# Lower bounds on the two sigmoid arguments in the layer 1 epilogue, with the vector engine's chain semaphore recounted

A Trainium2 kernel in raw Bass, reviewed for correctness before it was run.

## The reference

~~~python
import numpy as np
import jax
import jax.numpy as jnp
def _softmax(x, axis=-1):
    return jax.nn.softmax(x, axis=axis)
def _gelu(x):
    return jax.nn.gelu(x, approximate=True)
def _silu(x):
    return jax.nn.silu(x)
def _sigmoid(x):
    return jax.nn.sigmoid(x)
def _layernorm(x, axis=-1, eps=1e-05):
    m = jnp.mean(x, axis=axis, keepdims=True)
    v = jnp.var(x, axis=axis, keepdims=True)
    return (x - m) / jnp.sqrt(v + eps)
def _scatter_add(tgt, idx, src, axis=0):
    return tgt.at[idx].add(src)
def _segment_sum(src, seg, n):
    return jax.ops.segment_sum(src, seg, n)
kernel_name = 'mk_adj_preln_d4_adj_r2_abf3d5'
def setup_inputs(seed: int=0):
    np.random.seed(seed)
    _w = jnp.asarray
    def _rec_inputs():
        import jax
        import jax.numpy as jnp
        _gk = jax.random.key(seed)
        x = -0.0002928 + 1 * jax.random.normal(jax.random.fold_in(_gk, 1), (3327, 256), jnp.float32)
        _w = (1.0 + jnp.arange(3327, dtype=jnp.float32)) ** (-0.5)
        _w = _w / _w.mean()
        _pij = jnp.clip(0.00240457 * _w[:, None] * _w[None, :], 0.0, 1.0)
        _a = jax.random.uniform(jax.random.fold_in(_gk, 2), (3327, 3327)) < _pij
        _a = jnp.logical_or(_a, jnp.swapaxes(_a, -1, -2))
        _a = jnp.logical_or(_a, jnp.eye(3327, dtype=bool))
        _af = _a.astype(jnp.float32)
        _af = _af * jax.random.uniform(jax.random.fold_in(_gk, 3), (3327, 3327), jnp.float32, 0.05, 5.41998)
        adj = _af
        return (x, adj)
    x, adj = _rec_inputs()
    def _L0_gnn_setup():
        import jax, jax.numpy as jnp
        import numpy as np
        N = 4096
        D = 256
        EPS = 1e-12
        key = jax.random.key(seed)
        k1, k2 = jax.random.split(key)
        cur = jax.random.normal(k1, (N, D), dtype=jnp.float32)
        incidence_m = jax.random.normal(k2, (N, N), dtype=jnp.float32)
        return {'cur': cur, 'incidence_m': incidence_m}
    _L0_gnn_all = _L0_gnn_setup()
    _L0_gnn_in = {k: v for k, v in _L0_gnn_all.items() if k in ()}
    del _L0_gnn_all
    def _L1_gnn_setup():
        import jax, jax.numpy as jnp
        import numpy as np
        N = 3072
        D_IN = 256
        D_OUT = 256
        DENSITY = 0.005
        key = jax.random.key(seed)
        ks = jax.random.split(key, 12)
        x = jax.random.normal(ks[0], (N, D_IN), dtype=jnp.float32)
        adj_a = (jax.random.uniform(ks[1], (N, N)) < DENSITY).astype(jnp.float32)
        adj_b = (jax.random.uniform(ks[2], (N, N)) < DENSITY).astype(jnp.float32)
        W_sa = jax.random.normal(ks[3], (D_IN, D_OUT), dtype=jnp.float32) * (1.414 / np.sqrt(D_IN + D_OUT))
        a_sa = jax.random.normal(ks[4], (1, 2 * D_OUT), dtype=jnp.float32) * (1.414 / np.sqrt(1 + 2 * D_OUT))
        stdv = 1.0 / np.sqrt(D_OUT)
        W_gcnb = jax.random.uniform(ks[5], (D_IN, D_OUT), minval=-stdv, maxval=stdv, dtype=jnp.float32)
        b_gcnb = jax.random.uniform(ks[6], (D_OUT,), minval=-stdv, maxval=stdv, dtype=jnp.float32)
        s = 1.0 / np.sqrt(2 * D_IN)
        Wa = jax.random.uniform(ks[7], (1, 2 * D_IN), minval=-s, maxval=s, dtype=jnp.float32)
        ba = jax.random.uniform(ks[8], (1,), minval=-s, maxval=s, dtype=jnp.float32)
        Wb = jax.random.uniform(ks[9], (1, 2 * D_IN), minval=-s, maxval=s, dtype=jnp.float32)
        bb = jax.random.uniform(ks[10], (1,), minval=-s, maxval=s, dtype=jnp.float32)
        return {'x': x, 'adj_a': adj_a, 'adj_b': adj_b, 'W_sa': W_sa, 'a_sa': a_sa, 'W_gcnb': W_gcnb, 'b_gcnb': b_gcnb, 'Wa': Wa, 'ba': ba, 'Wb': Wb, 'bb': bb}
    _L1_gnn_all = _L1_gnn_setup()
    _L1_gnn_in = {k: v for k, v in _L1_gnn_all.items() if k in ('W_sa', 'a_sa', 'W_gcnb', 'b_gcnb', 'Wa', 'ba', 'Wb', 'bb')}
    del _L1_gnn_all
    def _L2_gnn_setup():
        import jax, jax.numpy as jnp
        import numpy as np
        N = 4096
        D = 256
        key = jax.random.key(seed)
        ks = jax.random.split(key, 6)
        s = 1.0 / np.sqrt(D)
        return {'x': jax.random.normal(ks[0], (N, D), jnp.float32), 'spatial_encoding': jax.random.normal(ks[1], (N, N), jnp.float32), 'edge_encoding': jax.random.normal(ks[2], (N, N), jnp.float32), 'Wq': jax.random.normal(ks[3], (D, D), jnp.float32) * s, 'bq': jnp.zeros((D,), jnp.float32), 'Wk': jax.random.normal(ks[4], (D, D), jnp.float32) * s, 'bk': jnp.zeros((D,), jnp.float32), 'Wv': jax.random.normal(ks[5], (D, D), jnp.float32) * s, 'bv': jnp.zeros((D,), jnp.float32)}
    _L2_gnn_all = _L2_gnn_setup()
    _L2_gnn_in = {k: v for k, v in _L2_gnn_all.items() if k in ('Wq', 'bq', 'Wk', 'bk', 'Wv', 'bv')}
    del _L2_gnn_all
    def _L3_gnn_setup():
        import jax, jax.numpy as jnp
        import numpy as np
        N = 4096
        D = 256
        L = 2
        NEG_SLOPE = 0.01
        def _gat_layer(x, W, adj):
            proj = x @ W
            Wh, Ws = jnp.split(proj, 2, axis=-1)
            scores = Wh @ Ws.T
            a = jax.nn.softmax(scores, axis=-1) * adj
            out = a @ Wh
            out = out + x
            return jax.nn.leaky_relu(out, NEG_SLOPE)
        key = jax.random.key(seed)
        k1, k2, k3 = jax.random.split(key, 3)
        inputs = jax.random.normal(k1, (N, D), dtype=jnp.float32)
        adj = jax.random.randint(k2, (N, N), 0, 2).astype(jnp.float32)
        W_stack = jax.random.normal(k3, (L, D, 2 * D), dtype=jnp.float32) * (1.0 / np.sqrt(D))
        return {'inputs': inputs, 'adj': adj, 'W_stack': W_stack}
    _L3_gnn_all = _L3_gnn_setup()
    _L3_gnn_in = {k: v for k, v in _L3_gnn_all.items() if k in ('W_stack',)}
    del _L3_gnn_all
    return {'x': x, 'adj': adj, 'L1_gnn_W_sa': _L1_gnn_in['W_sa'], 'L1_gnn_a_sa': _L1_gnn_in['a_sa'], 'L1_gnn_W_gcnb': _L1_gnn_in['W_gcnb'], 'L1_gnn_b_gcnb': _L1_gnn_in['b_gcnb'], 'L1_gnn_Wa': _L1_gnn_in['Wa'], 'L1_gnn_ba': _L1_gnn_in['ba'], 'L1_gnn_Wb': _L1_gnn_in['Wb'], 'L1_gnn_bb': _L1_gnn_in['bb'], 'L2_gnn_Wq': _L2_gnn_in['Wq'], 'L2_gnn_bq': _L2_gnn_in['bq'], 'L2_gnn_Wk': _L2_gnn_in['Wk'], 'L2_gnn_bk': _L2_gnn_in['bk'], 'L2_gnn_Wv': _L2_gnn_in['Wv'], 'L2_gnn_bv': _L2_gnn_in['bv'], 'L3_gnn_W_stack': _L3_gnn_in['W_stack']}
def reference(x, adj, L1_gnn_W_sa, L1_gnn_a_sa, L1_gnn_W_gcnb, L1_gnn_b_gcnb, L1_gnn_Wa, L1_gnn_ba, L1_gnn_Wb, L1_gnn_bb, L2_gnn_Wq, L2_gnn_bq, L2_gnn_Wk, L2_gnn_bk, L2_gnn_Wv, L2_gnn_bv, L3_gnn_W_stack):
    import jax
    import jax.numpy as jnp
    def _L0_gnn_ref(cur, incidence_m):
        import jax, jax.numpy as jnp
        import numpy as np
        N = 4096
        D = 256
        EPS = 1e-12
        mask = incidence_m > 0
        head = jax.lax.stop_gradient(mask.astype(incidence_m.dtype))
        head = head / jnp.maximum(jnp.sqrt(jnp.sum(head * head, axis=-1, keepdims=True)), EPS)
        inc = incidence_m + head
        edge_fea = inc @ cur
        edge_degree = jnp.sum(inc, axis=-1, keepdims=True)
        return edge_fea / edge_degree
    def _L1_gnn_ref(x, adj_a, adj_b, W_sa, a_sa, W_gcnb, b_gcnb, Wa, ba, Wb, bb):
        import jax, jax.numpy as jnp
        import numpy as np
        N = 3072
        D_IN = 256
        D_OUT = 256
        DENSITY = 0.005
        type_sum_a = adj_a @ x
        type_sum_b = adj_b @ x
        attn_a = jax.nn.sigmoid(jnp.concatenate([type_sum_a, x], axis=1) @ Wa.T + ba)
        attn_b = jax.nn.sigmoid(jnp.concatenate([type_sum_b, x], axis=1) @ Wb.T + bb)
        h = x @ W_sa
        Hd = h.shape[1]
        s_left = h @ a_sa[0, :Hd]
        s_right = h @ a_sa[0, Hd:]
        scores = s_left[:, None] + s_right[None, :]
        e = jnp.where(adj_a != 0, jnp.exp(-jax.nn.leaky_relu(scores, 0.01)), 0.0)
        attn = e / (jnp.sum(e, axis=1, keepdims=True) + 1e-05)
        x_a = attn @ h
        x_b = adj_b @ (x @ W_gcnb) + b_gcnb
        return jax.nn.sigmoid(attn_a * x_a + attn_b * x_b)
    def _L2_gnn_ref(x, spatial_encoding, edge_encoding, Wq, bq, Wk, bk, Wv, bv):
        import jax, jax.numpy as jnp
        import numpy as np
        N = 4096
        D = 256
        q = x @ Wq.T + bq
        k = x @ Wk.T + bk
        v = x @ Wv.T + bv
        scale = 1.0 / jnp.sqrt(jnp.asarray(q.shape[-1], q.dtype))
        a = q @ k.T * scale + spatial_encoding + edge_encoding
        attn = jax.nn.softmax(a, axis=-1)
        return attn @ v
    def _L3_gnn_ref(inputs, adj, W_stack):
        import jax, jax.numpy as jnp
        import numpy as np
        N = 4096
        D = 256
        L = 2
        NEG_SLOPE = 0.01
        def _gat_layer(x, W, adj):
            proj = x @ W
            Wh, Ws = jnp.split(proj, 2, axis=-1)
            scores = Wh @ Ws.T
            a = jax.nn.softmax(scores, axis=-1) * adj
            out = a @ Wh
            out = out + x
            return jax.nn.leaky_relu(out, NEG_SLOPE)
        x = inputs
        for l in range(W_stack.shape[0]):
            x = _gat_layer(x, W_stack[l], adj)
        return x
    h = jnp.maximum(_layernorm(x, axis=-1), 0.0)
    x = x + _L0_gnn_ref(h, adj)
    h = jnp.maximum(_layernorm(x, axis=-1), 0.0)
    x = x + _L1_gnn_ref(h, adj, adj, L1_gnn_W_sa, L1_gnn_a_sa, L1_gnn_W_gcnb, L1_gnn_b_gcnb, L1_gnn_Wa, L1_gnn_ba, L1_gnn_Wb, L1_gnn_bb)
    h = jnp.maximum(_layernorm(x, axis=-1), 0.0)
    x = x + _L2_gnn_ref(h, adj, adj, L2_gnn_Wq, L2_gnn_bq, L2_gnn_Wk, L2_gnn_bk, L2_gnn_Wv, L2_gnn_bv)
    h = jnp.maximum(_layernorm(x, axis=-1), 0.0)
    x = x + _L3_gnn_ref(h, adj, L3_gnn_W_stack)
    return x
_drawn_inputs = setup_inputs
def setup_inputs(seed=0):
    import zlib
    import numpy as np
    out = dict(_drawn_inputs(seed))
    spreads = {'L2_gnn_bq': (0.0, 0.781), 'L2_gnn_bk': (0.0, 2.0), 'L2_gnn_bv': (0.0, 0.1)}
    factors = {'L1_gnn_W_sa': 4.031, 'L1_gnn_a_sa': 8.0, 'L1_gnn_b_gcnb': 43.302}
    for name, (base, spread) in spreads.items():
        noise = np.random.default_rng([zlib.crc32(name.encode()), seed]).standard_normal(out[name].shape)
        drawn = base * np.exp(spread * noise) if base else spread * noise
        out[name] = jnp.asarray(drawn.astype(out[name].dtype))
    for name, factor in factors.items():
        out[name] = (out[name] * factor).astype(out[name].dtype)
    return out
~~~

## The kernel before

This version produced NaN or inf:

~~~text
NonfiniteError: dt.float32@stat0_set:[[40, 128], [1, 2]]_acted has 5 nonfinite elements, 1.953125%
~~~

Parts that the change does not touch are left out, as marked.

~~~python
from contextlib import ExitStack
from types import SimpleNamespace
import concourse.bass as bass
from concourse import mybir
P = 128
D = 256
DC = D // P
N = 3327
NB = -(-N // P)
NP = NB * P
CW = 512
NCH = -(-NP // CW)
GSTEPS = 2 * NCH
LN_EPS = 1e-5
LOW = -3.0e38
F32 = mybir.dt.float32
F32R = mybir.dt.float32r
ALU = mybir.AluOpType
ACT = mybir.ActivationFunctionType
AX = mybir.AxisListType
SCORES_AT = [(0, 1), (2, 3), (4,), (5,), (6,), (), ()]
assert [c for cs in SCORES_AT for c in cs] == list(range(NCH))
def width(c):
    return min(CW, NP - c * CW)
def live(c):
    return min(CW, N - c * CW)
def cols(c, w):
    return slice(c * CW, c * CW + w)
def wait_past(engine, semaphore, value):
    if isinstance(value, int) and value <= 0:
        return
    engine.wait_ge(semaphore, value)
def blocks(engine, slot):
    pairs = NB // 2
    for k in range(2):
        slot(0, k)
    with engine.Fori(1, pairs - 1) as half:
        for k in range(2):
            slot(half, k)
    for k in range(2):
        slot(pairs - 1, k)
def following(half, k):
    return (half, 1) if k == 0 else (half + 1, 0)
def is_last(half, k):
    return isinstance(half, int) and 2 * half + k == NB - 1
def graph_layers(nc, x, adj, eye, w_sa, a_sa, w_gcnb, b_gcnb, gate_w, gate_b, w_q, w_k, w_v, b_q, b_k,
                 b_v, w_stack, out):
    with ExitStack() as ctx:
        def sb(name, shape, dt=F32):
            return ctx.enter_context(nc.sbuf_tensor(name, shape, dt))
        def sem(name):
            return ctx.enter_context(nc.semaphore(name))
        def sems(name):
            return [sem(f"{name}{k}") for k in range(2)]
        ps = ctx.enter_context(nc.psum_tensor("ps", [P, 8, CW], F32))
        score_ps = [ps[:, k, :] for k in range(2)]
        turn_ps = [ps[:, 2 + k, :] for k in range(2)]
        sum_ps = [ps[:, 4 + k, :] for k in range(2)]
        small_ps = ps[:, 6, 0:D]
        turned_h_ps = ps[:, 7, 0:D]
        mix_ps = ps[:, 7, :]
        prep_a_ps = [ps[:, 6, 0:D], ps[:, 0, 0:D]]
        prep_b_ps = [ps[:, 7, :], ps[:, 1, :]]
        values = sb("values", [P, NB, 2, D], F32R)
        keys = sb("keys", [P, DC, 2, NP], F32R)
        values2 = keys[:].rearrange("p a b n -> p (a b n)").rearrange("p (j s d) -> p j s d", s=2, d=D)
        row_in = [sb(f"row_in{k}", [P, NP]) for k in range(2)]
        row = [sb(f"row{k}", [P, NP]) for k in range(2)]
        s_right = sb("s_right", [P, NP])
        s_left = sb("s_left", [P, NB, 2])
        turned_hi = [sb(f"turned_hi{k}", [P, CW], F32R) for k in range(2)]
        turned_lo = [sb(f"turned_lo{k}", [P, CW], F32R) for k in range(2)]
        query_hi = [sb(f"query_hi{k}", [P, DC, P], F32R) for k in range(2)]
        query_lo = [sb(f"query_lo{k}", [P, DC, P], F32R) for k in range(2)]
        weights = sb("weights", [P, DC, 3 * D])
        ident = sb("ident", [P, P])
        ht_in = [sb(f"ht_in{k}", [P, DC, P]) for k in range(2)]
        base = [sb(f"base{k}", [P, D]) for k in range(2)]
        side = [sb(f"side{k}", [P, D]) for k in range(2)]
        side2 = [sb(f"side2{k}", [P, D]) for k in range(2)]
        new_x = [sb(f"new_x{k}", [P, D]) for k in range(2)]
        new_h = [sb(f"new_h{k}", [P, D]) for k in range(2)]
        new_ht = [sb(f"new_ht{k}", [P, DC, P]) for k in range(2)]
        stat = [sb(f"stat{k}", [P, 40]) for k in range(2)]
        part = [sb(f"part{k}", [P, 2, NCH]) for k in range(2)]
        spare = [sb(f"spare{k}", [P, NCH + 1]) for k in range(2)]
        minus_half = sb("minus_half", [P, 1])
        plus_half = sb("plus_half", [P, 1])
        bias_row = sb("bias_row", [P, D])
        bias_col = sb("bias_col", [P, 2, DC])
        gate_cols = sb("gate_cols", [P, 2, 4])
        gate_bias = sb("gate_bias", [P, 2])
        fold = [sb(f"fold{k}", [P, DC, P]) for k in range(2)]
        sa_cols = weights[:, :, 0:D + 1]
        mix_cols = weights[:, :, D + 1:2 * D + 3]
        right_cols = weights[:, :, 2 * D + 3:2 * D + 3 + P]
        def dram(name, shape):
            return nc.dram_tensor(name, shape, F32, kind="Internal").ap()
        x_mid = [dram(f"x_mid{n}", (NB, P, D)) for n in range(4)]
        h_mid = [dram(f"h_mid{n}", (NB, P, D)) for n in range(3)]
        ht_mid = [dram(f"ht_mid{n}", (NB, P, DC, P)) for n in range(4)]
        adj_rows = adj.rearrange("(b p) n -> b p n", p=P)
        def st(k, a, w=1):
            return stat[k][:, a:a + w]
        consts_in = sem("consts_in")
        consts_set = sem("consts_set")
        out_stored = sems("out_stored")
        shared = {name: sem(name) for name in (
            "prep_hi", "prep_lo",
            "side_done", "sums_read")}
        shared.update({name: sems(name) for name in ("adj_in", "base_in", "ht_in")})
        frame = ["ready", "turned", "hi_done", "lo_done", "multiplied",
                 "chain2"]
        normed = ["var", "rstd"]
        features = ["h_done", "h_turned", "h_out"]
        attention = ["wts_in", "prep_mm", "query_mm", "query_hi", "query_lo",
                     "score_mm", "score_out", "top", "exp_done", "chain"]
        own_pairs = [["stored"], ["stored"], ["stored"], ["stored"], ["extra_in"]]
        own = [
            normed + features + ["prep_var", "prep_rstd", "prep_h", "prep_chain", "raw_done", "count_done",
                                 "inverse", "root", "chain"],
            normed + features + ["wts_in", "wts_set", "prep_mm", "prep_chain", "raw_done", "arg_done",
                                 "exp_done", "left_here", "ts_done", "ts_turned", "ts_out", "mix_mm", "gate_arg",
                                 "gate_exp", "sig_arg", "sig_exp"],
            normed + features + attention + ["prep_fold", "query_fold"],
            features + attention,
            ["h_out"] + attention,
        ]
        phases = []
        for n in range(5):
            named = {name: sem(f"{name}_{n}") for name in frame + own[n]}
            named.update({name: sems(f"{name}_{n}_") for name in ["prep_in"] + own_pairs[n]})
            phases.append(SimpleNamespace(**shared, **named, block0=NB * n, half0=NB // 2 * n,
                                          half1=NB // 2 * (n - 1)))
        block = ctx.enter_context(nc.Block())
        def alone(engine):
            engine.wait_ge(consts_in, 16)
        @block.sync
        def _(sp):
            sp.dma_start(ident[:], eye).then_inc(consts_in, 16)
            def at(array, b):
                if isinstance(b, int):
                    return array[b]
                view = array[bass.ds(b, 1)]
                names = " ".join("cde"[:len(array.shape) - 2])
                return view.rearrange(f"o p {names} -> (o p) {names}")
            def prep_loads(n, sources):
                s = phases[n]
                for k in range(2):
                    sp.dma_start(row_in[k][:], adj_rows[k]).then_inc(s.adj_in[k], 16)
                def slot(half, k):
                    wait_past(sp, s.prep_lo, 2 * half + k - 1 + s.block0)
                    for tile, array in sources:
                        sp.dma_start(tile[k][:], at(array, 2 * half + k)).then_inc(s.prep_in[k], 16)
                blocks(sp, slot)
            def layer_loads(n, base_from, ht_from, stores, adj_freed, adj_per, extra_from=None):
                s = phases[n]
                def load_adj(half, k):
# ... lines 159 to 166 left out
                def store(half, k):
                    b = 2 * half + k
                    sp.wait_ge(s.h_out, b + 1)
                    if n == 4:
                        sp.dma_start(at(out, b), new_x[k][:]).then_inc(out_stored[k], 16)
                        return
                    for tile, array in stores:
                        sp.dma_start(at(array, b), tile[k][:]).then_inc(s.stored[k], 16)
                sp.wait_ge(s.prep_lo, NB + s.block0)
                for k in range(2):
                    if ht_from is not None:
                        load_ht(0, k)
                def slot(half, k):
                    b = 2 * half + k
                    wait_past(sp, s.h_out, b - 1)
                    sp.dma_start(base[k][:], at(base_from, b)).then_inc(s.base_in[k], 16)
                    if extra_from is not None:
                        sp.dma_start(side2[k][:], at(extra_from, b)).then_inc(s.extra_in[k], 16)
                    if not (isinstance(half, int) and half == NB // 2 - 1):
                        if ht_from is not None:
                            load_ht(half + 1, k)
                        load_adj(half + 1, k)
# ... lines 189 to 197 left out
            prep_loads(0, [(base, x)])
            layer_loads(0, x, None, [(new_x, x_mid[0]), (new_h, h_mid[0]), (new_ht, ht_mid[0])],
                        lambda s: s.ready, NCH)
            s = phases[1]
# ... lines 202 to 207 left out
            sp.dma_start(gate_cols[:], gate_w).then_inc(s.wts_in, 16)
            sp.dma_start(gate_bias[:], gate_b).then_inc(s.wts_in, 16)
            prep_loads(1, [(base, h_mid[0]), (ht_in, ht_mid[0])])
            layer_loads(1, x_mid[0], ht_mid[0], [(new_x, x_mid[1]), (new_ht, ht_mid[1])],
                        lambda s: s.turned, GSTEPS)
            s = phases[2]
# ... lines 214 to 218 left out
            prep_loads(2, [(ht_in, ht_mid[1])])
            layer_loads(2, x_mid[1], ht_mid[1], [(new_x, x_mid[2]), (new_h, h_mid[1]), (new_ht, ht_mid[2])],
                        lambda s: s.score_out, NCH)
            for n in (3, 4):
# ... lines 223 to 226 left out
                if n == 3:
                    layer_loads(3, h_mid[1], ht_mid[2], [(new_x, h_mid[2]), (new_ht, ht_mid[3])],
                                lambda s: s.ready, NCH)
                else:
# ... lines 231 to 234 left out
        def _(pe):
# ... lines 236 to 255 left out
            def turn_h(s, half, k):
                pe.wait_ge(s.h_done, 2 * half + k + 1)
                src = new_x[k] if s is phases[3] else new_h[k]
                for i in range(DC):
                    mm = pe.transpose(turned_h_ps[:, i * P:(i + 1) * P], src[:, i * P:(i + 1) * P], ident[:])
# ... lines 261 to 321 left out
            def turn_ts(half, k):
                pe.wait_ge(s.ts_done, 2 * half + k + 1)
                for i in range(DC):
                    mm = pe.transpose(small_ps[:, i * P:(i + 1) * P], side2[k][:, i * P:(i + 1) * P], ident[:])
                mm.then_inc(s.ts_turned, 1)
            def mix(half, k):
                pe.wait_ge(s.ts_out, 2 * half + k + 1)
                pe.wait_ge(s.ht_in[k], 16 * (half + 1 + s.half1))
                for i in range(DC):
                    pe.matmul(mix_ps[:, 0:D + 2], fold[k][:, i, :], mix_cols[:, i, :], start=(i == 0), stop=False,
                              skip_group_check=True)
                for i in range(DC):
                    mm = pe.matmul(mix_ps[:, D:D + 2], ht_in[k][:, i, :], gate_cols[:, :, 2 + i], start=False,
                                   stop=(i == DC - 1), skip_group_check=True)
                mm.then_inc(s.mix_mm, 1)
# ... lines 337 to 409 left out
        def _(act):
# ... lines 411 to 498 left out
            def gate_exp(half, k):
                act.wait_ge(s.gate_arg, 2 * half + k + 1)
                act.activation(st(k, 2, 2), st(k, 0, 2), ACT.Exp, scale=-1.0).then_inc(s.gate_exp, 1)
            def sig_exp(half, k):
                act.wait_ge(s.sig_arg, 2 * half + k + 1)
                act.activation(side[k][:], side2[k][:], ACT.Exp, scale=-1.0).then_inc(s.sig_exp, 1)
            def layer1(half, k):
                b = 2 * half + k
# ... lines 507 to 589 left out
        def _(dve):
            nc.vector.memset(minus_half[:], -0.5).then_inc(consts_set, 1)
            nc.vector.memset(plus_half[:], 0.5).then_inc(consts_set, 1)
            def chained(semaphore, before):
                done = [0]
                def link(instruction):
                    done[0] += 1
                    instruction.then_inc(semaphore, 1)
                    dve.wait_ge(semaphore, before + done[0])
                return link
            def lo_part(s, g, c):
                value, j = g
                dve.wait_ge(s.hi_done, value + 1)
                wait_past(dve, s.multiplied, value - 1)
                dve.tensor_tensor(turned_lo[j][:, 0:width(c)], turn_ps[j][:, 0:width(c)],
                                  turned_hi[j][:, 0:width(c)].bitcast(F32), ALU.subtract).then_inc(s.lo_done, 1)
            def previous(half, k):
                return (half, 0) if k == 1 else (half - 1, 1)
            def take_wait(k, column):
                dve.memset(spare[k][:, column:column + 1], 0.0)
            def variance(link, src, k, semaphore):
                link(dve.bn_stats(st(k, 4, 6), src))
                take_wait(k, NCH)
                link(dve.bn_aggr(st(k, 10, 2), st(k, 4, 6)))
                dve.tensor_scalar(st(k, 12), st(k, 11), LN_EPS, None, ALU.add).then_inc(semaphore, 1)
            def relu_norm(link, src, k, rstd_ready, semaphore):
                rstd_ready()
                link(dve.tensor_scalar(new_h[k][:], src, st(k, 10), st(k, 13), ALU.subtract, ALU.mult))
                dve.tensor_scalar(new_h[k][:], new_h[k][:], 0.0, None, ALU.max).then_inc(semaphore, 1)
            s = phases[0]
            def prep0(half, k):
                b = 2 * half + k
                dve.wait_ge(s.prep_in[k], 16 * (half + 1))
                link = chained(s.prep_chain, 3 * b)
                variance(link, base[k][:], k, s.prep_var)
                relu_norm(link, base[k][:], k, lambda: dve.wait_ge(s.prep_rstd, b + 1), s.prep_h)
                dve.wait_ge(s.prep_hi, b + 1 + s.block0)
                dve.tensor_tensor(values[:, bass.ds(b, 1), 1, :].rearrange("p o d -> p (o d)"), new_h[k][:],
                                  values[:, bass.ds(b, 1), 0, :].rearrange("p o d -> p (o d)").bitcast(F32),
                                  ALU.subtract).then_inc(s.prep_lo, 1)
            blocks(dve, prep0)
            def inverse_norm(half, k):
                b = 2 * half + k
                link = chained(s.chain, 2 * b)
                dve.wait_ge(s.count_done, NCH * (b + 1))
                dve.tensor_reduce(st(k, 14), part[k][:, 0, :], AX.X, ALU.add).then_inc(s.inverse, 1)
                dve.wait_ge(s.root, b + 1)
                link(dve.tensor_scalar(st(k, 16), st(k, 15), 1e-12, None, ALU.max))
                link(dve.reciprocal(st(k, 16), st(k, 16)))
            def incidence(half, k, c):
                w = width(c)
                dve.scalar_tensor_tensor(out=row[k][:, cols(c, w)], in0=row[k][:, cols(c, w)], scalar=st(k, 16),
                                         in1=row_in[k][:, cols(c, w)], op0=ALU.mult, op1=ALU.add,
                                         accum_out=part[k][:, 1, c:c + 1]).then_inc(s.ready, 1)
            def epilogue0(half, k):
                b = 2 * half + k
                link = chained(s.chain2, 6 * b)
                link(dve.tensor_reduce(st(k, 17), part[k][:, 1, :], AX.X, ALU.add))
                link(dve.reciprocal(st(k, 18), st(k, 17)))
                dve.wait_ge(s.side_done, b + 1 + s.block0)
                dve.wait_ge(s.base_in[k], 16 * (half + 1 + s.half0))
                wait_stores(s, 3, half, k)
                dve.tensor_tensor(new_x[k][:], sum_ps[k][:, 0:D], side[k][:], ALU.add).then_inc(s.sums_read, 1)
                dve.wait_ge(s.sums_read, b + 1 + s.block0)
                link(dve.scalar_tensor_tensor(out=new_x[k][:], in0=new_x[k][:], scalar=st(k, 18), in1=base[k][:],
                                              op0=ALU.mult, op1=ALU.add))
                variance(link, new_x[k][:], k, s.var)
            def wait_stores(s, stores, half, k):
                wait_past(dve, s.stored[k], 16 * stores * half)
            def epilogue_h(s, half, k, per):
                b = 2 * half + k
                link = chained(s.chain2, per * b + per - 1)
                relu_norm(link, new_x[k][:], k, lambda: dve.wait_ge(s.rstd, b + 1), s.h_done)
            def layer0(half, k):
                b = 2 * half + k
                inverse_norm(half, k)
                incidence(half, k, 0)
                incidence(half, k, 1)
                for c in range(NCH):
                    if c + 2 < NCH:
                        incidence(half, k, c + 2)
                    lo_part(s, (NCH * b + c, (NCH * k + c) % 2), c)
                    if not (isinstance(half, int) and b == 0):
                        if c == 1:
                            epilogue0(*previous(half, k))
                        if c == 3:
                            epilogue_h(s, *previous(half, k), 6)
            end = (NB // 2 - 1, 1)
            blocks(dve, layer0)
            epilogue0(*end)
            epilogue_h(s, *end, 6)
            s = phases[1]
            dve.wait_ge(s.wts_in, 7 * 16)
            link = chained(s.prep_chain, 0)
            for i in range(DC):
                link(dve.tensor_tensor_reduce(row[1][:, 0:D], weights[:, i, 0:D], side[0][:], 1.0, 0.0, ALU.mult,
                                              ALU.add, sa_cols[:, i, D:D + 1]))
                link(dve.tensor_tensor_reduce(row[1][:, 0:D], weights[:, i, 0:D], side[1][:], 1.0, 0.0, ALU.mult,
                                              ALU.add, st(0, 20 + i)))
            link(dve.memset(row[1][:, 0:P], 1.0))
            for i in range(DC):
                link(dve.tensor_scalar(right_cols[:, i, :], row[1][:, 0:P], st(0, 20 + i), None, ALU.mult))
            dve.tensor_copy(mix_cols[:, :, D:D + 2], gate_cols[:, :, 0:DC].rearrange("p g c -> p c g"))\
               .then_inc(s.wts_set, 1)
            def prep1(half, k):
                b = 2 * half + k
                dve.wait_ge(s.prep_hi, b + 1 + s.block0)
                dve.tensor_scalar(s_left[:, bass.ds(b, 1), 0], prep_b_ps[k][:, D:D + 1], 1.0, None, ALU.mult)
                dve.tensor_scalar(s_left[:, bass.ds(b, 1), 1], prep_b_ps[k][:, D:D + 1], -0.01, None, ALU.mult)
                dve.tensor_tensor(values[:, bass.ds(b, 1), 1, :].rearrange("p o d -> p (o d)"), base[k][:],
                                  values[:, bass.ds(b, 1), 0, :].rearrange("p o d -> p (o d)").bitcast(F32),
                                  ALU.subtract)
                dve.tensor_tensor(values2[:, bass.ds(b, 1), 1, :].rearrange("p o d -> p (o d)"),
                                  prep_b_ps[k][:, 0:D],
                                  values2[:, bass.ds(b, 1), 0, :].rearrange("p o d -> p (o d)").bitcast(F32),
                                  ALU.subtract).then_inc(s.prep_lo, 1)
            blocks(dve, prep1)
            def argument(half, k, c):
                b = 2 * half + k
                w = width(c)
                dve.wait_ge(s.raw_done, NCH * b + c + 1)
                dve.scalar_tensor_tensor(out=row[k][:, cols(c, w)], in0=row[k][:, cols(c, w)], scalar=99.0,
                                         in1=s_right[:, cols(c, w)], op0=ALU.mult, op1=ALU.add)\
                   .then_inc(s.arg_done, 1)
            def masked(half, k, c):
                b = 2 * half + k
                w = width(c)
                dve.wait_ge(s.adj_in[k], 16 * (half + 1 + s.half0))
                dve.wait_ge(s.exp_done, NCH * b + c + 1)
                dve.scalar_tensor_tensor(out=row[k][:, cols(c, w)], in0=row_in[k][:, cols(c, w)], scalar=0.0,
                                         in1=row[k][:, cols(c, w)], op0=ALU.not_equal, op1=ALU.mult,
                                         accum_out=part[k][:, 0, c:c + 1]).then_inc(s.ready, 1)
            def left(half, k):
                dve.tensor_scalar(st(k, 26, 2), s_left[:, bass.ds(2 * half + k, 1), :]
                                  .rearrange("p o t -> p (o t)"), 1.0, None, ALU.mult).then_inc(s.left_here, 1)
            dve.wait_ge(s.prep_lo, NB + s.block0)
            left(0, 0)
            for c in range(NCH):
                argument(0, 0, c)
            for c in range(NCH):
                masked(0, 0, c)
            PER1 = 14
            def sums1(half, k):
                b = 2 * half + k
                link = chained(s.chain2, PER1 * b)
                dve.wait_ge(s.side_done, b + 1 + s.block0)
                dve.tensor_tensor(side2[k][:], sum_ps[k][:, 0:D], side[k][:], ALU.add).then_inc(s.ts_done, 1)
                wait_stores(s, 2, half, k)
                dve.tensor_tensor(new_x[k][:], score_ps[k][:, 0:D], new_h[k][:], ALU.add).then_inc(s.sums_read, 1)
                link(dve.tensor_reduce(st(k, 14), part[k][:, 0, :], AX.X, ALU.add))
                link(dve.tensor_scalar(st(k, 15), st(k, 14), 1e-5, None, ALU.add))
                link(dve.reciprocal(st(k, 16), st(k, 15)))
            def gates1(half, k):
                b = 2 * half + k
                dve.wait_ge(s.mix_mm, b + 1)
                dve.tensor_tensor(st(k, 0, 2), mix_ps[:, D:D + 2], gate_bias[:], ALU.add).then_inc(s.gate_arg, 1)
                link = chained(s.chain2, PER1 * b + 3)
                link(dve.tensor_tensor(side2[k][:], mix_ps[:, 0:D], bias_row[:], ALU.add))
            def mixed1(half, k):
                b = 2 * half + k
                link = chained(s.chain2, PER1 * b + 4)
                dve.wait_ge(s.gate_exp, b + 1)
                link(dve.tensor_scalar(st(k, 20, 2), st(k, 2, 2), 1.0, None, ALU.add))
                link(dve.reciprocal(st(k, 22, 2), st(k, 20, 2)))
                link(dve.tensor_tensor(st(k, 24), st(k, 22), st(k, 16), ALU.mult))
                link(dve.tensor_scalar(side2[k][:], side2[k][:], st(k, 23), None, ALU.mult))
                dve.scalar_tensor_tensor(out=side2[k][:], in0=new_x[k][:], scalar=st(k, 24), in1=side2[k][:],
                                         op0=ALU.mult, op1=ALU.add).then_inc(s.sig_arg, 1)
            def result1(half, k):
                b = 2 * half + k
                link = chained(s.chain2, PER1 * b + 8)
                dve.wait_ge(s.sig_exp, b + 1)
                dve.wait_ge(s.base_in[k], 16 * (half + 1 + s.half0))
                link(dve.tensor_scalar(new_x[k][:], side[k][:], 1.0, None, ALU.add))
                link(dve.reciprocal(new_x[k][:], new_x[k][:]))
                link(dve.tensor_tensor(new_x[k][:], new_x[k][:], base[k][:], ALU.add))
                variance(link, new_x[k][:], k, s.var)
            def layer1(half, k):
                b = 2 * half + k
                if not is_last(half, k):
                    left(*following(half, k))
                for g in range(GSTEPS):
                    lo_part(s, (GSTEPS * b + g, g % 2), g % NCH)
                    if not is_last(half, k):
                        if g < NCH:
                            argument(*following(half, k), g)
                        else:
                            masked(*following(half, k), g - NCH)
                    if not (isinstance(half, int) and b == 0):
                        prev = previous(half, k)
                        if g == 1:
                            sums1(*prev)
                        if g == 6:
                            gates1(*prev)
                        if g == 7:
                            mixed1(*prev)
                        if g == 9:
                            result1(*prev)
                        if g == 11:
                            epilogue_h(s, *prev, PER1)
            blocks(dve, layer1)
            sums1(*end)
            gates1(*end)
            mixed1(*end)
            result1(*end)
            epilogue_h(s, *end, PER1)
            for n in (2, 3, 4):
                s = phases[n]
                if n == 2:
                    dve.wait_ge(s.wts_in, 6 * 16)
                    for k in range(2):
                        dve.memset(row[k][:, N:NP], 0.0)
                def prep(half, k):
                    b = 2 * half + k
                    if n == 2:
                        dve.wait_ge(s.prep_mm, b + 1)
                        wait_past(dve, s.prep_hi, b - 1 + s.block0)
                        dve.tensor_tensor(fold[k][:], prep_a_ps[k].rearrange("p (c n) -> p c n", c=DC),
                                          bias_col[:, 1, :, None].broadcast_to((P, DC, P)), ALU.add)
                        dve.tensor_tensor(new_h[k][:], prep_b_ps[k][:, 0:D], bias_row[:], ALU.add)\
                           .then_inc(s.prep_fold, 1)
                        key_src = fold[k][:]
                        value_src = new_h[k][:]
                    else:
                        key_src = prep_a_ps[k].rearrange("p (c n) -> p c n", c=DC)
                        value_src = prep_b_ps[k][:, 0:D]
                    dve.wait_ge(s.prep_hi, b + 1 + s.block0)
                    dve.tensor_tensor(keys[:, :, 1, bass.ds(b * P, P)], key_src,
                                      keys[:, :, 0, bass.ds(b * P, P)].bitcast(F32), ALU.subtract)
                    dve.tensor_tensor(values[:, bass.ds(b, 1), 1, :].rearrange("p o d -> p (o d)"), value_src,
                                      values[:, bass.ds(b, 1), 0, :].rearrange("p o d -> p (o d)").bitcast(F32),
                                      ALU.subtract).then_inc(s.prep_lo, 1)
                blocks(dve, prep)
                def query_fold_part(half, k):
                    b = 2 * half + k
                    dve.wait_ge(s.query_mm, b + 1)
                    dve.tensor_tensor(fold[k][:], small_ps.rearrange("p (c n) -> p c n", c=DC),
                                      bias_col[:, 0, :, None].broadcast_to((P, DC, P)), ALU.add)\
                       .then_inc(s.query_fold, 1)
                def query_lo_part(half, k):
                    b = 2 * half + k
                    dve.wait_ge(s.query_hi, b + 1)
                    if n == 2:
                        dve.scalar_tensor_tensor(out=query_lo[k][:], in0=fold[k][:], scalar=1.0 / 32,
                                                 in1=query_hi[k][:].bitcast(F32), op0=ALU.mult,
                                                 op1=ALU.subtract).then_inc(s.query_lo, 1)
                    else:
                        dve.tensor_tensor(query_lo[k][:], small_ps.rearrange("p (c n) -> p c n", c=DC),
                                          query_hi[k][:].bitcast(F32), ALU.subtract).then_inc(s.query_lo, 1)
                def score_out(half, k, c):
                    b = 2 * half + k
                    j = (NCH * k + c) % 2
                    w = live(c)
                    dve.wait_ge(s.score_mm, NCH * b + c + 1)
                    wait_past(dve, s.turned, NCH * (b - 2) + c + 1)
                    top = part[k][:, 0, c:c + 1]
                    if n == 2:
                        dve.wait_ge(s.adj_in[k], 16 * (half + 1 + s.half0))
                        take_wait(k, c)
                        dve.tensor_tensor_reduce(row[k][:, cols(c, w)], score_ps[j][:, 0:w],
                                                 row_in[k][:, cols(c, w)], 2.0, LOW, ALU.add, ALU.max, top)\
                           .then_inc(s.score_out, 1)
                    else:
                        dve.tensor_scalar(row[k][:, cols(c, w)], score_ps[j][:, 0:w], 1.0, LOW, ALU.mult,
                                          ALU.max, accum_out=top).then_inc(s.score_out, 1)
                def row_top(half, k):
                    b = 2 * half + k
                    dve.wait_ge(s.score_out, NCH * (b + 1))
                    link = chained(s.chain, b)
                    link(dve.tensor_reduce(st(k, 0), part[k][:, 0, :], AX.X, ALU.max))
                    dve.tensor_scalar(st(k, 1), st(k, 0), -1.0, None, ALU.mult).then_inc(s.top, 1)
                def weigh(half, k, c):
                    b = 2 * half + k
                    w = live(c)
                    if n == 2:
                        return
                    dve.wait_ge(s.exp_done, NCH * b + c + 1)
                    dve.wait_ge(s.adj_in[k], 16 * (half + 1 + s.half0))
                    dve.tensor_tensor(row[k][:, cols(c, w)], row[k][:, cols(c, w)], row_in[k][:, cols(c, w)],
                                      ALU.mult).then_inc(s.ready, 1)
                for k in range(2):
                    if n == 2:
                        query_fold_part(0, k)
                    query_lo_part(0, k)
                for c in range(NCH):
                    score_out(0, 0, c)
                def epilogue(half, k):
                    b = 2 * half + k
                    link = chained(s.chain2, {2: 6, 3: 3, 4: 4}[n] * b)
                    link(dve.tensor_reduce(st(k, 17), part[k][:, 1, :], AX.X, ALU.add))
                    link(dve.reciprocal(st(k, 18), st(k, 17)))
                    dve.wait_ge(s.side_done, b + 1 + s.block0)
                    dve.wait_ge(s.base_in[k], 16 * (half + 1 + s.half0))
                    if n < 4:
                        wait_stores(s, {2: 3, 3: 2}[n], half, k)
                    else:
                        wait_past(dve, out_stored[k], 16 * half)
                    dve.tensor_tensor(new_x[k][:], sum_ps[k][:, 0:D], side[k][:], ALU.add)\
                       .then_inc(s.sums_read, 1)
                    dve.wait_ge(s.sums_read, b + 1 + s.block0)
                    link(dve.scalar_tensor_tensor(out=new_x[k][:], in0=new_x[k][:], scalar=st(k, 18),
                                                  in1=base[k][:], op0=ALU.mult, op1=ALU.add))
                    if n == 2:
                        variance(link, new_x[k][:], k, s.var)
                        return
                    leaky = dve.scalar_tensor_tensor(out=new_x[k][:], in0=new_x[k][:], scalar=0.01,
                                                     in1=new_x[k][:], op0=ALU.mult, op1=ALU.max)
                    if n == 3:
                        leaky.then_inc(s.h_done, 1)
                        return
                    link(leaky)
                    dve.wait_ge(s.extra_in[k], 16 * (half + 1))
                    dve.tensor_tensor(new_x[k][:], new_x[k][:], side2[k][:], ALU.add).then_inc(s.h_out, 1)
                def attend(half, k):
                    b = 2 * half + k
# ... lines 905 to 949 left out
def kernel(x, adj, L1_gnn_W_sa, L1_gnn_a_sa, L1_gnn_W_gcnb, L1_gnn_b_gcnb, L1_gnn_Wa, L1_gnn_ba, L1_gnn_Wb,
# ... lines 951 to 964 left out
    def on_all(a):
        return plain(np.tile(plain(a).reshape(1, -1), (P, 1)))
# ... lines 967 to 986 left out
    args = [nc.dram_tensor(name, a.shape, mybir.dt.from_np(a.dtype), kind="ExternalInput").ap()
            for name, a in arrays.items()]
    out = nc.dram_tensor("out", (NB, P, D), F32, kind="ExternalOutput").ap()
# ... lines 990 to 993 left out
~~~

## The change

Layer 1 computes each sigmoid as 1 / (1 + exp(-x)), and hub rows of the adjacency give arguments so negative that the exponential overflows. The change raises both the gate arguments and the final sigmoid arguments to at least `SIGMOID_FROM = -87.0` before the Scalar engine's Exp, so the exponential stays finite and the sigmoid is still zero to working precision. Each bound is an in-place `tensor_scalar` with `ALU.max` that now carries the signal to the Scalar engine. The instruction before it joins the `chain2` chain, so `PER1` and the later offsets move to match.

~~~diff
--- before.py
+++ after.py
@@ -11,8 +11,9 @@
 CW = 512
 NCH = -(-NP // CW)
 GSTEPS = 2 * NCH
 LN_EPS = 1e-5
+SIGMOID_FROM = -87.0
 LOW = -3.0e38
 F32 = mybir.dt.float32
 F32R = mybir.dt.float32r
 ALU = mybir.AluOpType
@@ -727,9 +728,9 @@
             for c in range(NCH):
                 argument(0, 0, c)
             for c in range(NCH):
                 masked(0, 0, c)
-            PER1 = 14
+            PER1 = 16
             def sums1(half, k):
                 b = 2 * half + k
                 link = chained(s.chain2, PER1 * b)
                 dve.wait_ge(s.side_done, b + 1 + s.block0)
@@ -741,24 +742,26 @@
                 link(dve.reciprocal(st(k, 16), st(k, 15)))
             def gates1(half, k):
                 b = 2 * half + k
                 dve.wait_ge(s.mix_mm, b + 1)
-                dve.tensor_tensor(st(k, 0, 2), mix_ps[:, D:D + 2], gate_bias[:], ALU.add).then_inc(s.gate_arg, 1)
                 link = chained(s.chain2, PER1 * b + 3)
+                link(dve.tensor_tensor(st(k, 0, 2), mix_ps[:, D:D + 2], gate_bias[:], ALU.add))
+                dve.tensor_scalar(st(k, 0, 2), st(k, 0, 2), SIGMOID_FROM, None, ALU.max).then_inc(s.gate_arg, 1)
                 link(dve.tensor_tensor(side2[k][:], mix_ps[:, 0:D], bias_row[:], ALU.add))
             def mixed1(half, k):
                 b = 2 * half + k
-                link = chained(s.chain2, PER1 * b + 4)
+                link = chained(s.chain2, PER1 * b + 5)
                 dve.wait_ge(s.gate_exp, b + 1)
                 link(dve.tensor_scalar(st(k, 20, 2), st(k, 2, 2), 1.0, None, ALU.add))
                 link(dve.reciprocal(st(k, 22, 2), st(k, 20, 2)))
                 link(dve.tensor_tensor(st(k, 24), st(k, 22), st(k, 16), ALU.mult))
                 link(dve.tensor_scalar(side2[k][:], side2[k][:], st(k, 23), None, ALU.mult))
-                dve.scalar_tensor_tensor(out=side2[k][:], in0=new_x[k][:], scalar=st(k, 24), in1=side2[k][:],
-                                         op0=ALU.mult, op1=ALU.add).then_inc(s.sig_arg, 1)
+                link(dve.scalar_tensor_tensor(out=side2[k][:], in0=new_x[k][:], scalar=st(k, 24), in1=side2[k][:],
+                                              op0=ALU.mult, op1=ALU.add))
+                dve.tensor_scalar(side2[k][:], side2[k][:], SIGMOID_FROM, None, ALU.max).then_inc(s.sig_arg, 1)
             def result1(half, k):
                 b = 2 * half + k
-                link = chained(s.chain2, PER1 * b + 8)
+                link = chained(s.chain2, PER1 * b + 10)
                 dve.wait_ge(s.sig_exp, b + 1)
                 dve.wait_ge(s.base_in[k], 16 * (half + 1 + s.half0))
                 link(dve.tensor_scalar(new_x[k][:], side[k][:], 1.0, None, ALU.add))
                 link(dve.reciprocal(new_x[k][:], new_x[k][:]))
~~~

## The check

The check is the build for the chip, then a run in the instruction-level simulator with its race detector on. The run must end, and the outputs must be finite and agree with the reference within bounds. The ways it can end:

A. it passes
B. a data race: two accesses to the same memory (SBUF, PSUM or DRAM) that nothing orders, a PSUM bank conflict among them
C. a semaphore race: a wait that different increments can meet, or an increment or clear that is not ordered with a wait and can change what the wait sees
D. deadlock or hang: instructions wait on each other for ever, whether the build finds the cycle, the simulator stops, or the run times out
E. NaN or inf turns up in an output or on the way
F. wrong values: finite, but they differ from the reference by more than the check allows
G. a read of memory that was never written or still holds another tile's data, or an access out of bounds
H. the build refuses the kernel: no space, an operand or instruction that the hardware rules do not allow, or a check of the builder such as low-precision accumulation
I. the chip stops the program with an error

## The review, before the run

**Semaphore counts on `chain2`, phase 1, per block.**
- `sums1` starts at 16b and links three times, reaching 16b+3.
- `gates1` starts at `PER1 * b + 3` and links the gate add and the `side2` add, reaching 16b+5. The bound between them increments only `gate_arg`.
- `mixed1` starts at `PER1 * b + 5` and links add, reciprocal, product, scale and the `scalar_tensor_tensor`, reaching 16b+10. The bound increments `sig_arg`.
- `result1` starts at `PER1 * b + 10`. Three links plus `bn_stats` and `bn_aggr` in `variance` reach 16b+15.
- `epilogue_h` uses `per * b + per - 1`, which is 16b+15, and links once to 16b+16.

The next block starts at 16(b+1), so the count closes. `previous` walks blocks in order, and the tail calls after `blocks(dve, layer1)` use the same functions. Phases 0, 2, 3 and 4 have their own `chain2` and multipliers (6, 6, 3, 4), which are untouched. `PER1` is local to the vector program. The Scalar and Tensor programs are only partly visible, but nothing shown there waits on `chain2`.

**Same-engine read after write.** The Trainium skill's VectorE page says the pipeline drain does not make a dependent read safe without a semaphore. Both new in-place reads follow a `link`, which waits on the producer's own increment. `st(k, 0, 2)` is written under `link` before its bound, and `side2[k]` is written under `link` before its bound.

**Vector to Scalar.** `gate_arg` and `sig_arg` still rise once per block, now on the bound. `gate_exp` and `sig_exp` wait for `2 * half + k + 1`, so the Scalar engine reads the bounded value.

**Reuse.**
- `st(k, 0, 2)` is rewritten two blocks later. By then `mixed1` has waited on `gate_exp`.
- `side2[k]` is rewritten by the next `sums1` on that slot. By then `result1` has waited on `sig_exp`.
- `new_x[k]` is read by the now linked `scalar_tensor_tensor` and rewritten after `sig_exp`.
- `gates1` overwrites `side2[k]` after the transposes read it. `mix_mm` comes later in the Tensor queue than those transposes.

**PSUM bank 7.** `gates1` reads `mix_ps` twice, and the second read now comes slightly later. The next visible Tensor write there is `turn_h`, which waits on `h_done`. That is raised in `epilogue_h`, after both reads.

**Deadlock.** The added waits are on increments from instructions already issued on the same engine. No new cross-engine edge appears.

**Numerics.**
- The earlier error covers 128 x 2 elements of `stat0`, the shape of the `gate_exp` output, with five bad elements. That fits hub rows with arguments below about -88.7.
- exp(87) is about 6.1e37, below 3.4e38. Its reciprocal after adding 1 is about 1.6e-38, still a normal float.
- `st(k, 16)` is at most 1e5 because of the added 1e-5, so `st(k, 24)` cannot overflow.
- The final argument includes `adj_b @ (x @ W_gcnb)`, which reaches hundreds in hub rows. It needs the second bound and gets it.
- Large positive arguments only underflow the Exp.
- Against the reference, the changed sigmoid differs from zero by about 1e-38.

**Other non-finite sources.** The attention exponent in phase 1 is -leaky_relu, so it grows only by 0.01 per unit of negative score. Phases 2 to 4 subtract the row maximum, so their sums are at least about 1. The padded row got through phase 0 in the earlier run.

**Operands and shapes.** The new instructions match forms already used, such as the in-place `ALU.max` in `relu_norm`. No buffer or semaphore is added.

**Least trust.** The earlier run stopped in the first gate Exp of phase 1, so it says nothing about phases 2 to 4. The visible parts there close: `prep_fold`, `query_fold`, the `(score + adj) * 2` scaling with queries at 1/32, and the zeroed pad column. The elided Tensor and Scalar code cannot be checked.

Chances: A 0.77, B 0.05, C 0.02, D 0.02, E 0.05, F 0.06, G 0.01, H 0.01, I 0.01.

Forecast: A

## The result

The version passed the check.

## Why

The change holds because each bound is ordered on both sides and the chain counts were moved with it.

**The earlier failure.** The version before stopped with "dt.float32@stat0_set:[[40, 128], [1, 2]]_acted has 5 nonfinite elements, 1.953125%". Five of 256 elements is 1.953125 %, and 256 is 128 partitions by 2 columns. In the visible code this fits `act.activation(st(k, 2, 2), st(k, 0, 2), ACT.Exp, scale=-1.0)` on slot 0. fp32 overflows in exp(-x) once x falls below about -88.7. With the bound at -87 the largest exponential is about 6.1e37, and 1 / (1 + 6.1e37) is about 1.6e-38, still a normal number. A bound of -89 would have left exp(89), about 4.5e38, above the fp32 limit.

**The gate bound reads the result of the add just before it.** The add is inside `link`, which increments `chain2` and makes the Vector engine wait for that increment. Without the link, the in-place `tensor_scalar` would read `st(k, 0, 2)` with nothing ordering it after the write.

**The Scalar engine must see the bounded value.** `.then_inc(s.gate_arg, 1)` moved from the add to the bound, and `.then_inc(s.sig_arg, 1)` from the `scalar_tensor_tensor` to the bound. Left on the earlier instruction, either signal would let Exp read the tile while the bound rewrites it, and Exp could still take an unbounded argument.

**The two bounds are not counted on `chain2`.** Their completion comes back through the Scalar engine: `dve.wait_ge(s.gate_exp, b + 1)` in `mixed1` and `dve.wait_ge(s.sig_exp, b + 1)` in `result1`. Both waits precede the next rewrite of `st(k, 0, 2)` or `side2[k]` for that slot.

**The chain counts.** Per block, `sums1` takes 16b to 16b+3, `gates1` to 16b+5, `mixed1` to 16b+10, `result1` to 16b+15 and `epilogue_h` to 16b+16. The last uses `per * b + per - 1`, so it follows `PER1` without an edit. An offset one too low, such as `PER1 * b + 4` kept in `mixed1`, would make its first link wait for 16b+5. That value is already reached, so the reciprocal would no longer be ordered after the add. An offset one too high would wait for an increment that only comes later on the same engine, and the Vector engine would stop.

**PSUM bank 7.** `gates1` reads `mix_ps` twice, both under `link`. `turn_h`, which writes that bank, waits on `h_done`. The next `mix` waits on `ts_out`; in the visible code `turn_ts` waits on `ts_done`, raised by the next `sums1`, later in Vector order than `gates1`. The step from `ts_turned` to `ts_out` is left out above, so that link is inferred.

**What stays open.** The earlier message does not give a block number or the argument values, so the hub-row account is an inference from the input generator. Both bounds came in together. A version with only the gate bound was not run, so the need for the second is reasoned and not shown. The pass does show that, in the simulator, the run goes through phases 2 to 4 and the outputs are within the bounds.

## On a chip

The pass does not show how the chip's Exp behaves near an argument of 87: the Trainium skill's page "ScalarE: Activation LUTs" describes a piecewise cubic with an error budget of 400 ULP for exp, and its measured figures cover [1,2), with figures computed from the tables only over [-10,10]. Nothing shown says how the Vector engine's reciprocal treats a result close to the smallest normal fp32 value. No chip run is shown.

## The review in hindsight

The forecast was right. The deciding step was the recount of `chain2` from 16b to 16b+16 over all five functions, including the one that takes its offset from `per`, together with the check that `gate_arg` and `sig_arg` now sit on the bounds.

Two statements went further than the lines allow, and one point was left short. "The earlier run stopped in the first gate Exp of phase 1" is not in the message, which names only slot 0 of `stat`. The remark that the final argument "reaches hundreds in hub rows" was given without numbers, although the generator allows a rough estimate. For bank 7 the review closed only `turn_h`; the next `mix` also writes that bank, and its order through `ts_done` deserved a line. None of these changes the result.

## What to carry to other kernels

When an instruction is added between a producer and a signal, move the signal to the new last writer and order the new read after the old write; the Trainium skill's VectorE page states that the pipeline drain does not make a same-engine read after write safe. Where waits compare against running totals, recount every start offset and the per-trip total, including offsets computed in shared helpers. For a sigmoid built from Exp, pick a bound whose exponential and whose reciprocal both stay in the normal fp32 range, and look for every other Exp in the same path.
